# A change to a kernel

A Trainium2 kernel in raw Bass. Each change is traced through the code before it is run; then its result is given, and at the end why.

## The inputs

From the reference program:

~~~python
kernel_name = 'mk_audio_tower_d1_tok_audfeat2048_r4_dc79f2'
~~~

The reference program's inputs, by name, type and shape:

~~~text
x: float32 [32, 256, 512]
L0_tok_Wqkv: float32 [1536, 512]
L0_tok_b_qkv: float32 [1536]
L0_tok_Wout: float32 [512, 512]
L0_tok_b_out: float32 [512]
L0_attn_Wq: float32 [512, 512]
L0_attn_bq: float32 [512]
L0_attn_Wkv: float32 [512, 256]
L0_attn_bkv: float32 [256]
L0_attn_Wo: float32 [512, 512]
L0_attn_bo: float32 [512]
L0_ffn_router_w: float32 [8, 512]
L0_ffn_w1: float32 [8, 512, 256]
L0_ffn_w2: float32 [8, 512, 256]
L0_ffn_w3: float32 [8, 256, 512]
~~~

## The kernel

This version passes the check below. Parts that the changes do not touch are left out, as marked.

~~~python
import itertools
import numpy as np
import concourse.bass as bass
from concourse import mybir
from contextlib import ExitStack
F32, F32R, BF16, U32 = mybir.dt.float32, mybir.dt.float32r, mybir.dt.bfloat16, mybir.dt.uint32
ACT, ALU, AX = mybir.ActivationFunctionType, mybir.AluOpType, mybir.AxisListType
P = 128
D = 512
KT = D // P
NH, HD = 16, 32
NG = 4
SEG = 64
T = 32 * P
NTILE = T // P
PAIR = 2 * P
NPAIR = NTILE // 2
SCALE = 1.0 / float(np.sqrt(HD))
EPS = 1e-5
NE = 8
# ... lines 21 to 23 left out
XROW = D + 1 + NE
CAP = T + P
SPARE = NBLOCK - 2 * T // P
NSLOT = NE * CAP + SPARE * P
PICKS = 11
DIRECT = 27
# ... lines 30 to 36 stand in the diff
        sb = lambda name, shape, dt=F32: ctx.enter_context(nc.sbuf_tensor("a_" + name, shape, dt))
        sem = lambda name: ctx.enter_context(nc.semaphore("a_" + name))
        bank = [ctx.enter_context(nc.psum_tensor(f"a_bank{i}", [P, 512], F32)) for i in range(8)]
        w_stage, w_hi, w_lo = wa_parts
# ... lines 41 to 51 left out
        k_blk = sb("k_blk", [P, 4, KT, 2, SEG])
        v_blk = [sb(f"v_blk{a}", [P, 2, 8, 64]) for a in range(2)]
        neg_max = [sb(f"neg_max{a}", [P, NH]) for a in range(2)]
        probs = [sb(f"probs{a}", [P, NH, SEG]) for a in range(2)]
        probs_T = sb("probs_T", [P, 8, P])
        sums = [sb(f"sums{a}", [P, NH]) for a in range(2)]
        recip = [sb(f"recip{a}", [P, NH]) for a in range(2)]
# ... lines 59 to 65 stand in the diff
        early_in = sem("early_in")
        wb_in = [sem(f"wb_in{c}") for c in range(3)]
        wb_hi_done, wb_split = sem("wb_hi_done"), sem("wb_split")
        w_hi_done, w_split = sem("w_hi_done"), sem("w_split")
# ... lines 70 to 72 left out
        s_full, max_done, exp_done = sem("s_full"), sem("max_done"), sem("exp_done")
        pT_full, pT_taken = sem("pT_full"), sem("pT_taken")
        recip_done, probs_scaled = sem("recip_done"), sem("probs_scaled")
        pv_full, y_hi_done, y_lo_done = sem("pv_full"), sem("y_hi_done"), sem("y_lo_done")
# ... lines 77 to 83 stand in the diff
        his = [w_hi[:, :, c] for c in cuts] + [wo_hi[:, :, :]]
        los = [w_lo[:, :, c] for c in cuts] + [wo_lo[:, :, :]]
        block = ctx.enter_context(nc.Block(no_gpsimd_drain=True))
        @block.sync
        def _(sp):
            sp.dma_start(x_raw[:], x_pairs[0, 0:1].rearrange("o p k t -> (o p) k t")).then_inc(x_in, 16)
            for c in range(4):
                sp.dma_start(stage[c], wqkv[:, :, cuts[c]]).then_inc(w_in[c], 16)
                if c == 0:
                    sp.dma_start(bqk_raw[:], bqk).then_inc(consts_in, 16)
                    sp.dma_start(bv_sb[:], bv).then_inc(consts_in, 16)
                    sp.dma_start(bout_sb[:], bout).then_inc(consts_in, 16)
            sp.dma_start(stage[4], wout).then_inc(w_in[4], 16)
            for dst, src in early_loads:
                sp.dma_start(dst, src).then_inc(early_in, 16)
            def store(p, a):
# ... lines 100 to 106 stand in the diff
                sp.dma_start(x_raw[:], x_pairs[0, bass.ds(p, 1)].rearrange("o p k t -> (o p) k t")).then_inc(x_in, 16)
            load(1)
            sp.wait_ge(w_split, 4)
            for c in range(3):
                sp.dma_start(wb_parts[c][0], wb[c]).then_inc(wb_in[c], 16)
# ... lines 112 to 114 left out
            with sp.Fori(2, NPAIR - 1) as p:
# ... lines 116 to 120 left out
            for a in range(2):
                sp.wait_ge(h1_stored[a], 16 * (NPAIR - 2))
            sp.dma_start(next_h1, h1_dram[0:P, :]).then_inc(next_h1_in, 16)
            for p in (NPAIR - 2, NPAIR - 1):
# ... lines 125 to 127 left out
                store(p, 1)
            store_b(NPAIR - 1, 0)
            store_b(NPAIR - 1, 1)
# ... lines 131 to 139 stand in the diff
            def split(p):
                pool.wait_ge(x_in, 16 * (p + 1))
                pool.sem_inc(pool_held, 1)
                pool.tensor_copy(x_hi[:], x_raw[:]).then_inc(x_hi_done, 1)
                pool.wait_ge(x_hi_done, p + 1)
                pool.tensor_tensor(x_lo[:], x_raw[:], x_hi[:].bitcast(F32), ALU.subtract).then_inc(x_split, 1)
            def add_bo(p):
                for a in range(2):
                    pool.wait_ge(h1_done, 2 * p + a + 1)
                    if not isinstance(p, int) or p > 0:
                        pool.wait_ge(h1b_stored[a], 16 * p)
                    pool.sem_inc(pool_held, 1)
                    pool.tensor_tensor(h1b[a][:], h1[a][:], bo_sb[:], ALU.add).then_inc(h1b_done, 1)
            def load_chunk(c):
                pool.dma_start(chunk_raw, chunks[bass.ds(c, 1)].rearrange("o p n -> (o p) n")).then_inc(chunk_in, 16)
            def split_chunk(c, more):
# ... lines 156 to 161 left out
                pool.tensor_tensor(chunk_lo, chunk_raw, chunk_hi.bitcast(F32), ALU.subtract).then_inc(chunk_lo_done, 1)
                pool.wait_ge(chunk_lo_done, c + 1)
                pool.sem_inc(pool_held, 1)
                for half, src in enumerate((chunk_hi, chunk_lo)):
                    pool.dma_start(halves_dram[half, bass.ds(c, 1)].rearrange("o p n -> (o p) n"), src.bitcast(F32)).then_inc(chunk_stored, 16)
# ... lines 167 to 172 left out
            pool.wait_ge(early_in, 16 * len(early_loads))
            for c in range(2):
                raw, hi, lo = wb_parts[c]
# ... lines 176 to 178 left out
                pool.tensor_tensor(lo, raw, hi.bitcast(F32), ALU.subtract).then_inc(wb_split, 1)
            def prepare(p, first_chunk, count):
                pool.wait_ge(v_full, 2 * p)
                split(p)
                add_bo(p - 2)
                for k in range(count):
                    split_chunk(first_chunk + k, True)
            for p in range(2, 6):
                prepare(p, 3 * (p - 2), 3)
            with pool.Fori(6, NPAIR - 1) as p:
                prepare(p, 2 * p, 2)
# ... lines 190 to 196 stand in the diff
            for c in range(5):
                act.wait_ge(w_in[c], 16)
                nc.scalar.copy(his[c], stage[c]).then_inc(w_hi_done, 1)
            act.wait_ge(scaled_bias, 1)
            act.wait_ge(zeroed, 3)
            def take_qk(p):
                for i in range(2):
                    act.wait_ge(qk_full, 4 * p + i + 1)
                    for ft in (2 * i, 2 * i + 1):
                        last = nc.scalar.activation(q_T[:, ft, :], bank[i][:, (ft % 2) * PAIR:(ft % 2 + 1) * PAIR],
                                                    ACT.Identity, bias=bqk_sb[:, ft:ft + 1], scale=SCALE)
                    last.then_inc(q_taken, 1)
                for i in range(2):
                    act.wait_ge(qk_full, 4 * p + i + 3)
                    for ft in (2 * i, 2 * i + 1):
# ... lines 212 to 217 left out
            def exps(p, a, i):
# ... lines 219 to 222 left out
                last.then_inc(exp_done, 1)
            def y_high(p, a):
                act.wait_ge(pv_full, 2 * p + a + 1)
                nc.scalar.copy(y_hi[a][:].rearrange("p k t -> p (k t)"), bank[5][:]).then_inc(y_hi_done, 1)
            def iteration(p, new, old):
                if new:
                    take_qk(p)
                if old:
                    y_high(p - 1, 0)
                if new:
                    exps(p, 0, 0)
                if old:
                    y_high(p - 1, 1)
                if new:
                    exps(p, 0, 1)
                    exps(p, 1, 0)
                    exps(p, 1, 1)
# ... lines 240 to 246 stand in the diff
            nc.vector.memset(v_blk[1][:], 0.0).then_inc(zeroed, 1)
            dve.wait_ge(x_in, 16)
            nc.vector.tensor_copy(x_hi[:], x_raw[:]).then_inc(x_hi_done, 1)
            dve.wait_ge(x_hi_done, 1)
            nc.vector.tensor_tensor(x_lo[:], x_raw[:], x_hi[:].bitcast(F32), ALU.subtract).then_inc(x_split, 1)
            dve.wait_ge(consts_in, 16 * 3)
            nc.vector.tensor_scalar(bqk_sb[:, 0:4], bqk_raw[:, 0:4], SCALE, None, ALU.mult)
            nc.vector.tensor_copy(bqk_sb[:, 4:8], bqk_raw[:, 4:8]).then_inc(scaled_bias, 1)
            for c in range(5):
                dve.wait_ge(w_hi_done, c + 1)
                nc.vector.tensor_tensor(los[c], stage[c], his[c].bitcast(F32), ALU.subtract).then_inc(w_split, 1)
            dve.wait_ge(zeroed, 3)
            def take_probs_T(p, a):
                for i in range(2):
                    dve.wait_ge(pT_full, 4 * p + 2 * a + i + 1)
                    nc.vector.tensor_copy(probs_T[:, 4 * i:4 * i + 4, :].rearrange("p h q -> p (h q)"),
                                          bank[4 + i][:]).then_inc(pT_taken, 1)
            def take_v(p, a, old):
                dve.wait_ge(v_full, 2 * p + a + 1)
                if old:
                    dve.wait_ge(pv_full, 2 * p + a - 1)
                for s in range(2):
                    for r in range(2):
                        src = bank[6 + a][64 * s:64 * s + 64, :].rearrange("p (h r d) -> p r h d", r=2, d=HD)[:, r]
                        b = bv_sb[64 * s:64 * s + 64, :].rearrange("p (h r d) -> p r h d", r=2, d=HD)[:, r]
# ... lines 272 to 286 stand in the diff
                                        y_hi[a][:].rearrange("p k t -> p (k t)").bitcast(F32), ALU.subtract).then_inc(y_lo_done, 1)
            def maxima(p, a):
                for i in range(2):
                    dve.wait_ge(s_full, 4 * p + 2 * a + i + 1)
                    nc.vector.tensor_reduce(neg_max[a][:, 8 * i:8 * i + 8], bank[2 * a + i][:].rearrange("p (h k) -> p h k", k=SEG),
                                            AX.X, ALU.max, negate=True).then_inc(max_done, 1)
            def take_out(p, a, peeled):
                dve.wait_ge(out_full, 2 * p + a + 1)
                if not peeled:
                    dve.wait_ge(h1_stored[a], 16 * p)
                    dve.wait_ge(h1b_done, 2 * p + a - 1)
                nc.vector.tensor_tensor(h1[a][:], bank[6 + a][:], bout_sb[:], ALU.add).then_inc(h1_done, 1)
            def iteration(p, new, old, first_old=False):
                if old:
                    scale_probs(p - 1, 0)
                    take_probs_T(p - 1, 0)
                    scale_probs(p - 1, 1)
                if new:
                    take_v(p, 0, old)
                if old:
                    y_low(p - 1, 0)
                    take_probs_T(p - 1, 1)
                if new:
                    maxima(p, 0)
                    maxima(p, 1)
                if new:
                    take_v(p, 1, old)
                if old:
                    y_low(p - 1, 1)
                if old:
                    take_out(p - 1, 0, first_old)
# ... lines 318 to 326 stand in the diff
                pe.wait_ge(x_split, p + 1)
                for i in range(4):
                    if first:
                        pe.wait_ge(w_split, min(i, 2) + 1)
                    else:
                        pe.wait_ge(exp_done, 4 * (p - 1) + i + 1)
                    for half in range(2):
                        e = (2 * i + half) * P
                        dst = bank[i][:, half * PAIR:(half + 1) * PAIR]
                        n = 0
                        for kt in range(KT):
                            for w, x in ((w_hi, x_hi), (w_hi, x_lo), (w_lo, x_hi)):
                                last = nc.tensor.matmul(dst, w[:, kt, e:e + P], x[:, kt, :], start=n == 0, stop=n == 3 * KT - 1)
                                n += 1
                    last.then_inc(qk_full, 1)
            def project_v(p, a, first):
                if first:
                    pe.wait_ge(w_split, 4)
                if not first:
                    pe.wait_ge(h1_done, 2 * (p - 1) + a - 1) if not isinstance(p, int) or p > 1 else None
# ... lines 347 to 353 left out
            def transpose_probs(p, a, peeled):
                if not peeled or a:
                    pe.wait_ge(y_lo_done, 2 * p + a)
                for i in range(2):
                    pe.wait_ge(probs_scaled, 4 * p + 2 * a + i + 1)
                    for hp in range(4 * i, 4 * i + 4):
                        last = nc.tensor.transpose(bank[4 + i][:, (hp % 4) * P:(hp % 4 + 1) * P],
                                                   probs[a][:, 2 * hp:2 * hp + 2, :].rearrange("p h k -> p (h k)"), ident[:])
                    last.then_inc(pT_full, 1)
            def scores(p, a):
# ... lines 364 to 366 left out
                for ft in range(KT):
                    for s in range(2):
                        for i in range(2):
                            r = slice(64 * i, 64 * i + 64)
                            last = nc.tensor.matmul(bank[2 * a + i][64 * s:64 * s + 64, ft * P:(ft + 1) * P],
                                                    q_T[r, ft, a * P + s * SEG:a * P + (s + 1) * SEG],
# ... lines 373 to 386 stand in the diff
                if new:
                    pe.wait_ge(v_taken, 2 * (p + 1) + a + 1)
                pe.wait_ge(w_split, 5)
                pe.wait_ge(y_lo_done, 2 * p + a + 1)
                n = 0
                for ft in range(KT):
                    for y, w in ((y_hi[a], wo_hi), (y_hi[a], wo_lo), (y_lo[a], wo_hi)):
                        last = nc.tensor.matmul(bank[6 + a][:], y[:, ft, :], w[:, ft, :], start=n == 0, stop=n == 3 * KT - 1)
                        n += 1
                last.then_inc(out_full, 1)
            def iteration(p, new, old, first_old=False):
                if new:
                    project_qk(p, not old)
                if old:
                    transpose_probs(p - 1, 0, first_old)
# ... lines 402 to 408 stand in the diff
                    transpose_probs(p - 1, 1, first_old)
                if new:
# ... lines 411 to 417 stand in the diff
            pe.wait_ge(early_in, 16 * len(early_loads))
# ... lines 419 to 425 stand in the diff
         "top": [sb(f"top{k}", [P, 4]) for k in range(2)], "hit": sb("hit", [P, 4, NE]), "hit_m8": sb("hit_m8", [P, 4, NE]),
         "choice": sb("choice", [P, 4]), "onehot": sb("onehot", [P, 4, 2, NE]), "rest": sb("rest", [P, 4, NE]),
         "gap": sb("gap", [P, 4]), "exp_gap": sb("exp_gap", [P, 4]), "denom": sb("denom", [P, 4]), "w": sb("w", [P, 4, 2]),
# ... lines 429 to 431 left out
    for n in ("prepared", "logits_taken", "picked", "gap_done", "chosen_done", "exp_gap_done", "ranked", "slot_steps", "ranks_taken", "w0_done", "weight_steps",
              "weighed", "xn2_stored", "pads_in"):
        r[n] = ctx.enter_context(nc.semaphore("r_" + n))
    r["held"] = held
    for n in ("xrow_in", "scattered"):
        r[n] = [ctx.enter_context(nc.semaphore(f"r_{n}{i}")) for i in range(4)]
    return r
def first_tile(c):
    if isinstance(c, int):
# ... lines 441 to 477 left out
def first_of_equals(nc, dve, r, m8, c, k):
    js = places(c)
    dve.wait_ge(r["picked"], PICKS * c + 6 * k + 2)
    nc.vector.tensor_tensor(r["hit_m8"][:, js], r["hit"][:, js], over_places(m8, c), ALU.mult).then_inc(r["picked"], 1)
    dve.wait_ge(r["picked"], PICKS * c + 6 * k + 3)
    nc.vector.tensor_reduce(r["choice"][:, js], r["hit_m8"][:, js], AX.X, ALU.min).then_inc(r["picked"], 1)
def mark_choice(nc, dve, r, logits, m8, c, k):
# ... lines 485 to 489 left out
    if k == 0:
        dve.wait_ge(r["picked"], PICKS * c + 5)
        nc.vector.scalar_tensor_tensor(r["rest"][:, js], r["onehot"][:, js, 0], -3e38, scores_for(r, logits, c, 0), ALU.mult, ALU.add).then_inc(r["picked"], 1)
    else:
        if some(c):
            dve.wait_ge(r["exp_gap_done"], c)
        nc.vector.tensor_tensor(r["gap"][:, js], r["top"][1][:, js], r["top"][0][:, js], ALU.subtract).then_inc(r["gap_done"], 1)
def mark_both(nc, dve, r, c):
# ... lines 498 to 501 left out
    nc.vector.tensor_tensor(r["chosen"][:, js], r["onehot"][:, js, 0], r["onehot"][:, js, 1], ALU.add).then_inc(r["chosen_done"], 1)
# ... lines 503 to 521 left out
        last = nc.tensor.matmul(ranks[:, (j + 1) * NE:(n + 1) * NE], r["ones"][:], r["chosen"][:, js.start + j].unsqueeze(1).to_broadcast([P, n - j, NE]),
                                start=False, stop=j == n - 1)
    last.then_inc(r["ranked"], 1)
def take_ranks(nc, dve, r, ranks, c):
# ... lines 526 to 528 left out
    nc.vector.tensor_tensor(r["slot_e"][:, js], ranks[:, 0:n * NE].rearrange("p (j e) -> p j e", e=NE), r["base"][:].unsqueeze(1).to_broadcast([P, n, NE]), ALU.add).then_inc(r["slot_steps"], 1)
    dve.wait_ge(r["slot_steps"], 4 * c + 1)
    nc.vector.tensor_tensor(r["base"][:], r["base"][:], ranks[:, n * NE:(n + 1) * NE], ALU.add).then_inc(r["ranks_taken"], 1)
def pick_slots(nc, dve, r, c):
    js = places(c)
    n = js.stop - js.start
    nc.vector.tensor_tensor(r["pick"][:, js], r["onehot"][:, js], r["slot_e"][:, js].unsqueeze(2).to_broadcast([P, n, 2, NE]), ALU.mult).then_inc(r["slot_steps"], 1)
    dve.wait_ge(r["slot_steps"], 4 * c + 2)
    nc.vector.tensor_reduce(r["slot_f"][:, js], r["pick"][:, js], AX.X, ALU.add).then_inc(r["slot_steps"], 1)
def first_weights(nc, dve, r, c):
    js = places(c)
    dve.wait_ge(r["exp_gap_done"], c + 1)
    nc.vector.tensor_scalar(r["denom"][:, js], r["exp_gap"][:, js], 1.0, None, ALU.add).then_inc(r["slot_steps"], 1)
    dve.wait_ge(r["slot_steps"], 4 * c + 4)
    nc.vector.reciprocal(r["w"][:, js, 0], r["denom"][:, js]).then_inc(r["w0_done"], 1)
def expert_weights(pool, r, tok, c, sent):
# ... lines 545 to 553 left out
    pool.tensor_tensor(r["w"][:, js, 1], r["w"][:, js, 0], r["exp_gap"][:, js], ALU.mult).then_inc(r["weight_steps"], 1)
    pool.tensor_copy(r["xrows"][:, rows, D], tok[:, bass.ds(first_tile(c), n)])
    pool.wait_ge(r["weight_steps"], 2 * c + 1)
    pool.tensor_tensor(r["w_e"][:, js], r["onehot"][:, js], r["w"][:, js].unsqueeze(3).to_broadcast([P, n, 2, NE]), ALU.mult).then_inc(r["weight_steps"], 1)
    pool.wait_ge(r["weight_steps"], 2 * c + 2)
    pool.tensor_tensor(r["xrows"][:, rows, D + 1:], r["w_e"][:, js, 0], r["w_e"][:, js, 1], ALU.add).then_inc(r["weighed"], 1)
def scatter_rows(pool, r, xs_dram, c, j, landed):
# ... lines 561 to 566 left out
    for k in range(2):
        pool.indirect_dma_start(xs_dram, bass.IndirectOffsetOnAxis(r["slot_u"][:, j, k:k + 1], 0), r["xrows"][:, row], None).then_inc(r["scattered"][j], 16)
def load_rows(sp, r, xn_dram, t, j, sent):
    sp.wait_ge(r["xn2_stored"], 16 * (t + 1))
    sp.sem_inc(r["held"], 1)
    if sent is not None:
        sp.wait_ge(r["scattered"][j], sent)
        sp.sem_inc(r["held"], 1)
    sp.dma_start(r["xrows"][:, j, 0:D], xn_dram[bass.ds(t * P, P), :]).then_inc(r["xrow_in"][j], 16)
# ... lines 576 to 582 stand in the diff
        sem = lambda name: ctx.enter_context(nc.semaphore("b_" + name))
        bank = [ctx.enter_context(nc.psum_tensor(f"b_bank{i}", [P, 512], F32)) for i in range(8)]
        (_, wq_hi, wq_lo), (_, wkv_hi, wkv_lo), (wo_stage, _, _) = wb_parts
        wo_hi, wo_lo = sb("wo_hi", [P, KT, D], F32R), sb("wo_lo", [P, KT, D], F32R)
        ident, mask_f, cos_sb, sin_sb, bq_sb, bk_sb, bv_sb, router_sb, part_sum = (small[n] for n in ("ident", "mask", "cos", "sin", "bq", "bk", "bv_col", "router", "part_sum"))
# ... lines 588 to 596 left out
        qT, kT = sb("qT", [P, 4, P]), sb("kT", [P, P])
        neg_max, sums, recip = sb("neg_max", [P, NH]), sb("sums", [P, NH]), sb("recip", [P, NH])
        probs = sb("probs", [P, NG, 4, P])
# ... lines 600 to 607 stand in the diff
        parts = sb("parts", [P, P])
        zeroed, consts_16 = sem("zeroed"), sem("consts_16")
        tables_in, consts_in = sem("tables_in"), r["pads_in"]
# ... lines 611 to 619 left out
        s_full, max_done, exp_done = sem("s_full"), sem("max_done"), sem("exp_done")
        recip_done, spread, rT_full, rT_taken = (sem(n) for n in ("recip_done", "spread", "rT_full", "rT_taken"))
        pT_full, pT_taken, pv_full = sem("pT_full"), sem("pT_taken"), sem("pv_full")
        y_done, y_hi_done, y_lo_done, wo_full = sem("y_done"), sem("y_hi_done"), sem("y_lo_done"), sem("wo_full")
# ... lines 624 to 629 left out
        block = ctx.enter_context(nc.Block(no_gpsimd_drain=True))
        @block.sync
        def _(sp):
            def load_h1(t):
                sp.wait_ge(xn1_done, t)
                sp.dma_start(h1, h1_dram[bass.ds(t * P, P), :]).then_inc(h1_in, 16)
            def load_residual(t):
                if not known(t) or t > 0:
                    sp.wait_ge(h2_done, t)
                sp.dma_start(resid[:], h1b_dram[bass.ds(t * P, P), :]).then_inc(resid_in, 16)
            def store_h2(t):
                sp.wait_ge(h2_done, t + 1)
                sp.dma_start(h2_dram[bass.ds(t * P, P), :], h2[:]).then_inc(h2_stored, 16)
            def store_xn2(t):
                sp.wait_ge(xn2_done, t + 1)
# ... lines 645 to 650 stand in the diff
                sp.dma_start(dst, src).then_inc(tables_in, 16)
            sp.dma_start(*w3_load).then_inc(consts_in, 16)
            load_h1(2)
            load_h1(3)
            def iteration(t, more_h1):
                store_h2(t - 2)
                load_residual(t - 1)
                if more_h1:
                    load_h1(t + 2)
                if not known(t) or t - 2 < DIRECT:
                    store_xn2(t - 2)
            def known_rows(t):
                load_rows(sp, r, xn_dram, t, (t + 1) % 4, sent_from(t))
            iteration(2, True)
            sp.dma_start(h2_dram[T:T + 3 * P, :], pads[:, 0:D]).then_inc(consts_in, 16)
            for j in range(SPARE):
                sp.dma_start(xs_dram[NE * CAP + j * P:NE * CAP + (j + 1) * P, :], pads[(j % 2) * P:(j % 2 + 1) * P, :]).then_inc(consts_in, 16)
# ... lines 668 to 684 left out
            sp.wait_ge(tables_in, 16 * len(tables))
# ... lines 686 to 688 left out
        def _(pool):
# ... lines 690 to 701 left out
            def spread_recip(t):
                pool.wait_ge(recip_done, t + 1)
                pool.sem_inc(pool_held, 1)
                pool.tensor_copy(recip_d[:].rearrange("p j g d -> p g j d"),
                                 recip[:].rearrange("p (g j) -> p g j", j=4).unsqueeze(3).to_broadcast([P, NG, 4, HD])).then_inc(spread, 1)
            def move_v(t):
                pool.wait_ge(v_taken, t + 1)
                if not known(t) or t > 0:
                    pool.wait_ge(pv_full, t)
                pool.sem_inc(pool_held, 1)
                pool.tensor_copy(v[:], v_next[:]).then_inc(v_moved, 1)
            def iteration(i, new, mid, late, next_norm):
                if next_norm:
                    rstd(i + 1, var1, rstd1, var1_done, rstd1_done)
                if new:
                    rotate(i)
                if mid:
                    spread_recip(i - 1)
                if late:
                    rstd(i - 2, var2, rstd2, var2_done, rstd2_done)
                if new:
                    move_v(i)
# ... lines 724 to 726 left out
            pool.wait_ge(tables_in, 16 * len(tables))
            pool.memset(r["ones"][:], 1.0).then_inc(r["prepared"], 1)
            pool.memset(r["chosen"][:, 4], 0.0).then_inc(r["prepared"], 1)
            pool.tensor_copy(r["before_16"][:], small["before"][:]).then_inc(r["prepared"], 1)
            pool.tensor_copy(r["base"][:], small["slot_base"][:]).then_inc(r["prepared"], 1)
# ... lines 732 to 767 left out
        def _(act):
            nc.scalar.copy(ident_16[:], ident[:])
            nc.scalar.copy(mask_16[:], mask_f[:]).then_inc(consts_16, 1)
            nc.scalar.copy(wo_hi[:], wo_stage).then_inc(w_hi_done, 1)
            def xT_high(t):
                act.wait_ge(xT_full, t + 1)
                nc.scalar.copy(xT_hi[:].rearrange("p k t -> p (k t)"), bank[4][:]).then_inc(xT_hi_done, 1)
            def take_v(t):
                act.wait_ge(k_taken, t + 1)
                if not known(t) or t > 0:
                    act.wait_ge(v_moved, t)
                nc.scalar.copy(v_next[:], bank[5][:, P:2 * P]).then_inc(v_taken, 1)
            def take_qT_kT(t):
# ... lines 781 to 783 left out
                nc.scalar.copy(kT[:], bank[6][:, 0:P]).then_inc(kT_taken, 1)
            def take_logits(t):
                act.wait_ge(logits_full, t + 1)
                nc.scalar.copy(logits[:, bass.ds(t * NE, NE)], bank[6][:, P:P + NE]).then_inc(logits_taken, 1)
# ... lines 788 to 795 left out
            def take_probs_T(t):
                for g in range(NG):
                    act.wait_ge(pT_full, 4 * t + g + 1)
                    nc.scalar.copy(probs_T[:, g, :], bank[g][:]).then_inc(pT_taken, 1)
# ... lines 800 to 802 left out
            def y_high(t):
                act.wait_ge(y_done, t + 1)
                nc.scalar.activation(y_hi[:].rearrange("p j t -> p (j t)"), y[:], ACT.Identity, bias=bv_sb[:]).then_inc(y_hi_done, 1)
# ... lines 806 to 808 left out
            def iteration(i, new, mid, routed, next_norm):
                if routed:
                    take_xn2_T(i - 3)
                if mid:
                    exps(i - 1, (3,))
                if new:
                    take_v(i)
                if mid:
                    take_probs_T(i - 1)
                    take_recip_T(i - 1)
                if new:
                    take_qT_kT(i)
                if next_norm:
                    xT_high(i + 1)
                if routed:
                    take_logits(i - 3)
                if mid:
                    y_high(i - 1)
                if new:
                    exps(i, (0, 1, 2))
# ... lines 829 to 851 left out
        def _(dve):
# ... lines 853 to 889 left out
            def maxima(t):
                for g in range(NG):
                    dve.wait_ge(s_full, 4 * t + g + 1)
                    nc.vector.tensor_reduce(neg_max[:, 4 * g:4 * g + 4], bank[g][:].rearrange("p (j k) -> p j k", j=4),
                                            AX.X, ALU.max, negate=True).then_inc(max_done, 1)
# ... lines 895 to 898 left out
            def y_low(t):
                dve.wait_ge(y_hi_done, t + 1)
                nc.vector.scalar_tensor_tensor(y_lo[:].rearrange("p j t -> p (j t)"), y[:], bv_sb[:],
                                               y_hi[:].rearrange("p j t -> p (j t)").bitcast(F32), ALU.add, ALU.subtract).then_inc(y_lo_done, 1)
# ... lines 903 to 1000 left out
        def _(pe):
            pe.wait_ge(consts_16, 1)
            def three_products(dst, parts):
                n, count = 0, 3 * len(parts)
# ... lines 1005 to 1054 left out
            def transpose_probs(t):
                for g in range(NG):
                    pe.wait_ge(exp_done, 4 * t + g + 1)
                    for j in range(4):
                        last = nc.tensor.transpose(bank[g][:, j * P:(j + 1) * P], probs[:, g, j], ident[:])
                    last.then_inc(pT_full, 1)
# ... lines 1061 to 1069 left out
            def weigh_values(t):
                pe.wait_ge(pT_taken, 4 * (t + 1))
                pe.wait_ge(v_moved, t + 1)
                if not known(t) or t > 1:
                    pe.wait_ge(parts_taken, t - 1)
                else:
                    pe.wait_ge(k_taken, t + 2)
                    pe.wait_ge(v_taken, t + 2)
                for g in range(NG):
                    last = nc.tensor.matmul(bank[5][g * HD:(g + 1) * HD, :], v[:, g * HD:(g + 1) * HD], probs_T[:, g, :], start=True, stop=True)
                last.then_inc(pv_full, 1)
            def project_out(t):
                pe.wait_ge(w_split, 1)
                pe.wait_ge(y_lo_done, t + 1)
                if not known(t) or t > 1:
                    pe.wait_ge(logits_taken, t - 1)
                if not known(t) or t < NTILE - 2:
                    pe.wait_ge(q_taken, t + 3)
                if known(t) and t == NTILE - 2:
                    pe.wait_ge(r["ranks_taken"], 7)
                if known(t) and t == NTILE - 1:
                    pe.wait_ge(h2_done, t)
                three_products(bank[6][:], [(y_hi[:, j], y_lo[:, j], wo_hi[:, j], wo_lo[:, j]) for j in range(4)]).then_inc(wo_full, 1)
# ... lines 1093 to 1119 left out
            def iteration(i, new, mid, late, routed, next_norm):
                if new:
                    project(i)
                if routed:
                    transpose_xn2(i - 3)
                if late:
                    project_out(i - 2)
                if routed:
                    route(i - 3, new)
                if mid:
                    transpose_probs(i - 1)
                    transpose_recip(i - 1, new)
                if new:
                    transpose_qk(i)
                if mid:
                    weigh_values(i - 1)
                if next_norm:
                    transpose_x(i + 1)
                if new:
                    mask(i)
                if routed:
                    add_parts(i - 3, new)
                if new:
                    scores(i)
# ... lines 1144 to 1148 left out
            def count(i, c):
# ... lines 1150 to 1171 left out
def routed_experts(nc, logits, r, halves_dram, halves, halves_in, w3, small, xn_dram, xs_dram, pads, out_dram):
    ctx = ExitStack()
    with ctx:
        sb = lambda name, shape, dt=F32: ctx.enter_context(nc.sbuf_tensor("d_" + name, shape, dt, side="right"))
        sem = lambda name: ctx.enter_context(nc.semaphore("d_" + name))
        bank = [ctx.enter_context(nc.psum_tensor(f"d_bank{i}", [P, 512], F32)) for i in range(8)]
        ident, expert_m8, up_to, slot_base, tok, col, block_at, others_all = (small[n] for n in ("ident", "expert_m8", "up_to", "slot_base", "tok", "col", "block_at", "others_all"))
# ... lines 1179 to 1181 left out
        count, count_i, nblk_i, nblk = sb("count", [P, NE]), sb("count_i", [P, NE], I32), sb("nblk_i", [P, NE], I32), sb("nblk", [P, NE])
# ... lines 1183 to 1247 left out
            def iteration(b, k, up, down, nxt, more):
                if down:
                    take_hidden(b - 1)
                if up:
                    gate_of(b, k % 2)
                if nxt:
                    take_x(b + 1)
                if more:
                    load_block(b + 3, (k + 3) % 4)
# ... lines 1257 to 1308 left out
        def _(dve):
# ... lines 1310 to 1346 left out
            def weigh(b, par, slot):
# ... lines 1348 to 1355 left out
                V.tensor_scalar(y[par][:], bank[6 + par][:], wg[par][:], None, ALU.mult).then_inc(y_done, 1)
            def iteration(b, k, up, down, nxt):
                if up:
                    hidden_of(b, k % 2)
                if nxt:
                    x_low(b + 1)
                if down:
                    weigh(b - 1, (k + 1) % 2, (k + 3) % 4)
# ... lines 1364 to 1410 left out
            def iteration(b, k, is_up, is_down, nxt, e_before=None):
                e = expert_of(b) if is_up else None
                if is_down:
                    transpose_hidden(b - 1, (k + 1) % 2)
                if is_up:
                    up(b, k % 2, e)
                if nxt:
                    transpose_x(b + 1, (k + 1) % 4)
                if is_down:
                    down(b - 1, (k + 1) % 2, e_before)
                return e
# ... lines 1422 to 1458 left out
SMALL = {"ident": [P, P], "mask": [P, 4, P], "part_sum": [P, NE], "cos": [P, HD], "sin": [P, HD], "bq": [P, D], "bk": [P, P], "bv_col": [P, 1], "bo": [P, D], "router": [P, KT, HD]}
TABLES = {"before": [P, P], "expert_m8": [P, NE], "expert_id": [P, NE], "up_to": [P, NE, NE], "slot_base": [P, NE], "tok": [P, NTILE],
          "col": [P, NBLOCK], "block_at": [P, NBLOCK], "others_all": [P, NBLOCK]}
def build(nc, a, out):
    h1_dram = nc.dram_tensor("h1_dram", (T, D), F32).ap()
    h1b_dram = nc.dram_tensor("h1b_dram", (T, D), F32).ap()
    xn_dram = nc.dram_tensor("xn_dram", (T, D), F32).ap()
    xs_dram = nc.dram_tensor("xs_dram", (NSLOT, XROW), F32).ap()
    with ExitStack() as ctx:
        base = (nc.sbuf_base + 31) // 32 * 32
        arena = ctx.enter_context(nc.sbuf_tensor("weights_arena", [P, 4 * W], F32))
        small = {n: ctx.enter_context(nc.sbuf_tensor("small_" + n, shape, F32, side="right")) for n, shape in {"ident": [P, P], **TABLES}.items()}
# ... lines 1471 to 1473 left out
        wb_parts = [
# ... lines 1475 to 1478 left out
        wa_parts = (in_arena(raw, 3 * D), over_arena("wqkv_hi", 0, 3 * D)[:], over_arena("wqkv_lo", W, 3 * D)[:])
# ... lines 1480 to 1482 left out
        halves_dram = nc.dram_tensor("halves_dram", (2, NTILE, P, D), F32).ap()
        w3 = arena[:, 0:NE * EXP3]
        halves = nc.alloc_sbuf_tensor_at("halves", [P, NE, 2, EXP12], F32R, offset=base + 4 * NE * EXP3)[:]
        assert NE * EXP3 + 3 * D <= 2 * W and NE * (EXP3 + 2 * EXP12) * 4 <= nc.sbuf_usable_end - base
        loads = lambda names: [(small[n][:], a[n]) for n in names]
        attention_ctx = ExitStack()
        small.update({n: attention_ctx.enter_context(nc.sbuf_tensor("small_" + n, shape, F32)) for n, shape in SMALL.items() if n != "ident"})
# ... lines 1490 to 1503 stand in the diff
def laid_out(x, L0_tok_Wqkv, L0_tok_b_qkv, L0_tok_Wout, L0_tok_b_out, L0_attn_Wq, L0_attn_bq, L0_attn_Wkv, L0_attn_bkv,
             L0_attn_Wo, L0_attn_bo, L0_ffn_router_w, L0_ffn_w1, L0_ffn_w2, L0_ffn_w3):
    c = np.ascontiguousarray
    by_rows = lambda w: c(np.asarray(w).reshape(KT, P, -1).transpose(1, 0, 2))
    repeated = lambda b: c(np.broadcast_to(np.asarray(b), (P, b.shape[0])))
    x_T = np.asarray(x).reshape(2 * NTILE, SEG, 2, D).transpose(2, 3, 0, 1).reshape(2, KT, P, NPAIR, PAIR)
# ... lines 1510 to 1514 left out
    return {
        "x_pairs": c(x_T.transpose(0, 3, 2, 1, 4)),
        "wqkv": by_rows(L0_tok_Wqkv.T),
# ... lines 1518 to 1542 left out
~~~

## The check

Each version is built for the chip and then run in the instruction-level simulator with its race detector on. The run must end, and the outputs must be finite and agree with the reference within bounds. A version can fail by a data race, a semaphore race, a deadlock, NaN or inf, wrong values, a read of memory that it has not written, or a refusal by the build. The simulator fills memory that was never written with NaN and refuses most reads of bytes that still belong to an earlier tile.

## Change 1, to the kernel above

~~~diff
--- before.py
+++ after.py
@@ -30,7 +30,7 @@
 W = KT * 3 * D
 EXP12 = KT * D
 EXP3 = 2 * D
-def dilated_attention(nc, x_pairs, wqkv, bqk, bv, wout, bout, bo_sb, h1_dram, h1b_dram, h1_stored, h1_out, next_h1, wa_parts, ident, early_loads, wb, wb_parts,
+def dilated_attention(nc, x_pairs, wqkv, bqk, bv, wout, bout, bo_sb, h1_dram, h1b_dram, h1_stored, h1b_stored, h1_out, h1b, next_h1, wa_parts, ident, early_loads, wb, wb_parts,
                       chunks, chunk_parts, halves_dram, held):
     ctx = ExitStack()
     with ctx:
@@ -59,7 +59,7 @@
         y_hi = [sb(f"y_hi{a}", [P, KT, P], F32R) for a in range(2)]
         y_lo = [sb(f"y_lo{a}", [P, KT, P], F32R) for a in range(2)]
         h1 = h1_out
-        h1b = [sb(f"h1b{a}", [P, D]) for a in range(2)]
+        last_probs_T = sb("last_probs_T", [P, 8, P])
         chunk_raw, chunk_hi, chunk_lo = chunk_parts
         consts_in, zeroed, scaled_bias = sem("consts_in"), sem("zeroed"), sem("scaled_bias")
         w_in = [sem(f"w_in{c}") for c in range(5)]
@@ -77,7 +77,7 @@
         out_full, h1_done = sem("out_full"), sem("h1_done")
         next_h1_in = sem("next_h1_in")
         pool_held = pe_held = held
-        h1b_done, h1b_stored = sem("h1b_done"), [sem(f"h1b_stored{a}") for a in range(2)]
+        h1b_done, last_taken = sem("h1b_done"), sem("last_taken")
         chunk_in, chunk_hi_done, chunk_lo_done, chunk_stored = sem("chunk_in"), sem("chunk_hi_done"), sem("chunk_lo_done"), sem("chunk_stored")
         cuts = [slice(0, PAIR), slice(PAIR, D), slice(D, 2 * D), slice(2 * D, 3 * D)]
         stage = [w_stage[:, :, c] for c in cuts] + [wo_stage[:, :, :]]
@@ -100,7 +100,10 @@
                 sp.wait_ge(h1_done, 2 * p + a + 1)
                 sp.dma_start(h1_dram[bass.ds((2 * p + a) * P, P), :], h1[a][:]).then_inc(h1_stored[a], 16)
             def store_b(p, a):
-                sp.wait_ge(h1b_done, 2 * p + a + 1)
+                if isinstance(p, int) and p == NPAIR - 1:
+                    sp.wait_ge(last_taken, 3 + a)
+                else:
+                    sp.wait_ge(h1b_done, 2 * p + a + 1)
                 sp.dma_start(h1b_dram[bass.ds((2 * p + a) * P, P), :], h1b[a][:]).then_inc(h1b_stored[a], 16)
             def load(p):
                 sp.wait_ge(x_split, p)
@@ -131,9 +134,6 @@
             sp.wait_ge(next_h1_in, 16)
             sp.wait_ge(early_in, 16 * len(early_loads))
             sp.wait_ge(wb_in[2], 16)
-            for a in range(2):
-                sp.wait_ge(h1_stored[a], 16 * NPAIR)
-                sp.wait_ge(h1b_stored[a], 16 * NPAIR)
         @block.gpsimd
         def _(pool):
             pool.memset(k_blk[:], 0.0).then_inc(zeroed, 1)
@@ -190,7 +190,6 @@
             prepare(NPAIR - 1, 2 * (NPAIR - 1), 1)
             add_bo(NPAIR - 2)
             split_chunk(NTILE - 1, False)
-            add_bo(NPAIR - 1)
             pool.wait_ge(chunk_stored, 2 * 16 * NTILE)
         @block.scalar
         def _(act):
@@ -240,7 +239,13 @@
             iteration(0, True, False)
             with act.Fori(1, NPAIR) as p:
                 iteration(p, True, True)
-            iteration(NPAIR, False, True)
+            last = NPAIR - 1
+            y_high(last, 0)
+            for i in range(2):
+                act.wait_ge(pT_full, 4 * last + 3 + i)
+                nc.scalar.copy(last_probs_T[:, 4 * i:4 * i + 4, :].rearrange("p h q -> p (h q)"), bank[i][:]).then_inc(last_taken, 1)
+            act.wait_ge(pv_full, 2 * last + 2)
+            nc.scalar.copy(y_hi[1][:].rearrange("p k t -> p (k t)"), bank[2][:]).then_inc(y_hi_done, 1)
         @block.vector
         def _(dve):
             nc.vector.memset(v_blk[0][:], 0.0).then_inc(zeroed, 1)
@@ -272,15 +277,21 @@
                         last = nc.vector.tensor_tensor(v_blk[a][64 * r:64 * r + 64, s, :, HD * r:HD * r + HD],
                                                        src, b, ALU.add)
                 last.then_inc(v_taken, 1)
+            def scale_half(p, a, i):
+                n = 4 * p + 2 * a + i + 1
+                hs = slice(8 * i, 8 * i + 8)
+                dve.wait_ge(exp_done, n)
+                nc.vector.reciprocal(recip[a][:, hs], sums[a][:, hs]).then_inc(recip_done, 1)
+                dve.wait_ge(recip_done, n)
+                nc.vector.tensor_tensor(probs[a][:, hs, :], probs[a][:, hs, :],
+                                        recip[a][:, hs].unsqueeze(2).to_broadcast([P, 8, SEG]), ALU.mult).then_inc(probs_scaled, 1)
             def scale_probs(p, a):
                 for i in range(2):
-                    n = 4 * p + 2 * a + i + 1
-                    hs = slice(8 * i, 8 * i + 8)
-                    dve.wait_ge(exp_done, n)
-                    nc.vector.reciprocal(recip[a][:, hs], sums[a][:, hs]).then_inc(recip_done, 1)
-                    dve.wait_ge(recip_done, n)
-                    nc.vector.tensor_tensor(probs[a][:, hs, :], probs[a][:, hs, :],
-                                            recip[a][:, hs].unsqueeze(2).to_broadcast([P, 8, SEG]), ALU.mult).then_inc(probs_scaled, 1)
+                    scale_half(p, a, i)
+            def add_bo(p, a):
+                dve.wait_ge(h1_done, 2 * p + a + 1)
+                dve.wait_ge(h1b_stored[a], 16 * p)
+                nc.vector.tensor_tensor(h1b[a][:], h1[a][:], bo_sb[:], ALU.add).then_inc(last_taken, 1)
             def y_low(p, a):
                 dve.wait_ge(y_hi_done, 2 * p + a + 1)
                 nc.vector.tensor_tensor(y_lo[a][:].rearrange("p k t -> p (k t)"), bank[5][:],
@@ -318,9 +329,34 @@
                     take_out(p - 1, 1, first_old)
             iteration(0, True, False)
             iteration(1, True, True, True)
-            with dve.Fori(2, NPAIR) as p:
+            with dve.Fori(2, NPAIR - 1) as p:
                 iteration(p, True, True)
-            iteration(NPAIR, False, True)
+            last = NPAIR - 1
+            scale_probs(last - 1, 0)
+            take_probs_T(last - 1, 0)
+            scale_probs(last - 1, 1)
+            take_v(last, 0, True)
+            y_low(last - 1, 0)
+            take_probs_T(last - 1, 1)
+            maxima(last, 0)
+            maxima(last, 1)
+            take_v(last, 1, True)
+            y_low(last - 1, 1)
+            scale_half(last, 0, 0)
+            take_out(last - 1, 0, False)
+            scale_half(last, 0, 1)
+            take_out(last - 1, 1, False)
+            take_probs_T(last, 0)
+            scale_half(last, 1, 0)
+            y_low(last, 0)
+            scale_half(last, 1, 1)
+            take_out(last, 0, False)
+            dve.wait_ge(y_hi_done, 2 * last + 2)
+            nc.vector.tensor_tensor(y_lo[1][:].rearrange("p k t -> p (k t)"), bank[2][:],
+                                    y_hi[1][:].rearrange("p k t -> p (k t)").bitcast(F32), ALU.subtract).then_inc(y_lo_done, 1)
+            add_bo(last, 0)
+            take_out(last, 1, False)
+            add_bo(last, 1)
         @block.tensor
         def _(pe):
             def project_qk(p, first):
@@ -373,14 +409,14 @@
                                                     k_blk[r, 2 * a + s, ft, :, :].rearrange("p h k -> p (h k)"), start=True, stop=True)
                             if ft == KT - 1 and s == 1:
                                 last.then_inc(s_full, 1)
-            def weigh_values(p, a):
-                pe.wait_ge(pT_taken, 4 * p + 2 * a + 2)
+            def weigh_values(p, a, dst, probs_T, taken, count):
+                pe.wait_ge(taken, count)
                 pe.wait_ge(v_taken, 2 * p + a + 1)
                 for ft in range(KT):
                     for r in range(2):
                         for s in range(2):
                             c = ft * P + s * SEG
-                            last = nc.tensor.matmul(bank[5][64 * r:64 * r + 64, c:c + SEG], v_blk[a][:, s, 2 * ft + r, :],
+                            last = nc.tensor.matmul(dst[64 * r:64 * r + 64, c:c + SEG], v_blk[a][:, s, 2 * ft + r, :],
                                                     probs_T[:, 4 * r + ft, s * SEG:(s + 1) * SEG], start=True, stop=True)
                 last.then_inc(pv_full, 1)
             def project_out(p, a, new):
@@ -402,7 +438,7 @@
                 if new:
                     project_v(p, 0, not old)
                 if old:
-                    weigh_values(p - 1, 0)
+                    weigh_values(p - 1, 0, bank[5], probs_T, pT_taken, 4 * (p - 1) + 2)
                 if new:
                     project_v(p, 1, not old)
                 if old:
@@ -411,7 +447,7 @@
                     scores(p, 0)
                     scores(p, 1)
                 if old:
-                    weigh_values(p - 1, 1)
+                    weigh_values(p - 1, 1, bank[5], probs_T, pT_taken, 4 * (p - 1) + 4)
                     project_out(p - 1, 0, new)
                     project_out(p - 1, 1, new)
             iteration(0, True, False)
@@ -419,7 +455,20 @@
             iteration(1, True, True, True)
             with pe.Fori(2, NPAIR) as p:
                 iteration(p, True, True)
-            iteration(NPAIR, False, True)
+            def transpose_last(i):
+                pe.wait_ge(probs_scaled, 4 * last + 3 + i)
+                for hp in range(4 * i, 4 * i + 4):
+                    t = nc.tensor.transpose(bank[i][:, (hp % 4) * P:(hp % 4 + 1) * P],
+                                            probs[1][:, 2 * hp:2 * hp + 2, :].rearrange("p h k -> p (h k)"), ident[:])
+                t.then_inc(pT_full, 1)
+            last = NPAIR - 1
+            transpose_probs(last, 0, False)
+            weigh_values(last, 0, bank[5], probs_T, pT_taken, 4 * last + 2)
+            transpose_last(0)
+            project_out(last, 0, False)
+            transpose_last(1)
+            weigh_values(last, 1, bank[2], last_probs_T, last_taken, 2)
+            project_out(last, 1, False)
 def routing_state(nc, ctx, held):
     sb = lambda name, shape, dt=F32: ctx.enter_context(nc.sbuf_tensor("r_" + name, shape, dt, side="right"))
     r = {"before_16": sb("before_16", [P, P], BF16), "ones": sb("ones", [P, P], BF16), "base": sb("base", [P, NE]),
@@ -576,7 +625,7 @@
 def load_half(engine, halves, halves_dram, halves_in, e, half):
     engine.dma_start(halves[:, e, half].rearrange("p (k n) -> p k n", k=KT),
                      halves_dram[half, e * KT:(e + 1) * KT].rearrange("k p n -> p k n")).then_inc(halves_in[e], 16)
-def causal_attention(nc, h1_dram, h1b_dram, h1, h1_stored, wb_parts, small, h2_dram, xn_dram, logits, tables, w3_load, r, xs_dram, pads, halves, halves_dram, halves_in):
+def causal_attention(nc, h1_dram, h1b_dram, h1, h1_stored, h1b_stored, h1b, wb_parts, small, h2_dram, xn_dram, logits, tables, w3_load, r, xs_dram, pads, halves, halves_dram, halves_in):
     ctx = ExitStack()
     with ctx:
         sb = lambda name, shape, dt=F32: ctx.enter_context(nc.sbuf_tensor("b_" + name, shape, dt))
@@ -600,8 +649,7 @@
         probs_T = sb("probs_T", [P, NG, 4 * P])
         recip_d, recip_T = sb("recip_d", [P, 4, NG, HD]), sb("recip_T", [P, 4 * P])
         y, y_hi, y_lo = sb("y", [P, 4 * P]), sb("y_hi", [P, 4, P], F32R), sb("y_lo", [P, 4, P], F32R)
-        resid = sb("resid", [P, D])
-        h2 = sb("h2", [P, D])
+        resid, h2 = h1b
         stats2, mv2, var2, rstd2 = sb("stats2", [P, 6]), sb("mv2", [P, 2]), sb("var2", [P, 1]), sb("rstd2", [P, 1])
         xn2 = sb("xn2", [P, D])
         xn2_T = sb("xn2_T", [P, KT, P])
@@ -645,6 +693,7 @@
                 sp.dma_start(xn_dram[bass.ds(t * P, P), :], xn2[:]).then_inc(xn2_stored, 16)
             for a in range(2):
                 sp.wait_ge(h1_stored[a], 16 * NPAIR)
+                sp.wait_ge(h1b_stored[a], 16 * NPAIR)
             load_h1(1)
             load_residual(0)
             for dst, src in tables:
@@ -1490,14 +1539,16 @@
         h1_out = [attention_ctx.enter_context(nc.sbuf_tensor(f"h1_out{i}", [P, D], F32)) for i in range(2)]
         next_h1 = attention_ctx.enter_context(nc.sbuf_tensor("next_h1", [P, D], F32))[:]
         held = ctx.enter_context(nc.semaphore("held"))
+        h1b_out = [attention_ctx.enter_context(nc.sbuf_tensor(f"h1b_out{i}", [P, D], F32)) for i in range(2)]
         h1_stored = [ctx.enter_context(nc.semaphore(f"h1_stored{i}")) for i in range(2)]
+        h1b_stored = [ctx.enter_context(nc.semaphore(f"h1b_stored{i}")) for i in range(2)]
         with nc.sbuf_tensor("chunk_lo", [P, D], F32R) as chunk_lo:
-            dilated_attention(nc, a["x_pairs"], a["wqkv"], a["bqk"], a["bv"], a["wout"], a["bout"], small["bo"], h1_dram, h1b_dram, h1_stored, h1_out, next_h1,
+            dilated_attention(nc, a["x_pairs"], a["wqkv"], a["bqk"], a["bv"], a["wout"], a["bout"], small["bo"], h1_dram, h1b_dram, h1_stored, h1b_stored, h1_out, h1b_out, next_h1,
                               wa_parts, small["ident"], loads(SMALL), (a["wq"], a["wkv"], a["wo"]), wb_parts, a["w12"], chunk_parts + (chunk_lo[:],), halves_dram, held)
         logits = ctx.enter_context(nc.sbuf_tensor("logits", [P, NTILE * NE], F32, side="right"))
         r = routing_state(nc, ctx, held)
         halves_in = [ctx.enter_context(nc.semaphore(f"halves_in{e}")) for e in range(NE)]
-        causal_attention(nc, h1_dram, h1b_dram, next_h1, h1_stored, wb_parts, small, out, xn_dram, logits, loads(TABLES),
+        causal_attention(nc, h1_dram, h1b_dram, next_h1, h1_stored, h1b_stored, h1b_out, wb_parts, small, out, xn_dram, logits, loads(TABLES),
                          (w3.rearrange("p (e n) -> p e n", e=NE), a["w3"].rearrange("e p n -> p e n")), r, xs_dram, a["pads"], halves, halves_dram, halves_in)
         attention_ctx.close()
         routed_experts(nc, logits, r, halves_dram, halves, halves_in, w3, small, xn_dram, xs_dram, a["pads"], out)
~~~

### Trace

1. The diff in order.
 - `dilated_attention` gains `h1b_stored` and `h1b`. The local `h1b` goes and `last_probs_T` [P, 8, P] arrives.
 - Semaphore `last_taken` is new, and `h1b_stored` moves to `build`.
 - SP: `store_b(15, a)` waits on `last_taken` 3 + a. The closing waits on `h1_stored` and `h1b_stored` go.
 - Pool: `add_bo(NPAIR - 1)` goes.
 - ACT: its tail is written out, with copies from banks 0, 1 and 2.
 - DVE: `scale_half` and `add_bo` are new. The loop stops before 15, and pair 15 plus the tail are written out.
 - PE: `weigh_values` takes dst, source and semaphore. The tail is written out with `transpose_last` into banks 0 and 1, and PV into bank 2.
 - Causal phase: `resid, h2 = h1b`, and SP also waits on `h1b_stored`.
 - `build`: `h1b_out` and `h1b_stored` are created.

2. Constants: T = 4096, NTILE = 32, NPAIR = 16, last = 15. DVE ran pairs 0, 1 and 2..15, then the drain. Now it runs 0, 1, 2..14, then pair 15 unrolled. The unrolled list repeats `scale_probs(14,0)`, `take_probs_T(14,0)`, `scale_probs(14,1)`, `take_v(15,0)`, `y_low(14,0)`, `take_probs_T(14,1)`, both `maxima`, `take_v(15,1)`, `y_low(14,1)`. Nothing from the old body is missing; `scale_half(15,0,·)` is interleaved with `take_out(14,·)`.

3. Can `scale_half(15,0,0)` block DVE before `take_out(14,0)`? It needs `exp_done` 61. ACT issues `exps(15,0,0)` before `y_high(14,1)`, and DVE has already passed `y_low(14,1)`, which waited `y_hi_done` 30. So that exp was issued earlier. For 62, `exps(15,0,1)` needs the maxima, which precede it. The inner waits of `exps` are left out. PE in trip 15 reaches `project_out(14,·,True)` with `v_taken` 31 and 32, both already given. No cycle here.

4. The tail by hand, PE against its suppliers.
 - `transpose_probs(15,0,False)`: `y_lo_done` 30, `probs_scaled` 61 and 62; gives `pT_full` 61, 62.
 - DVE `take_probs_T(15,0)` gives `pT_taken` 61, 62. `weigh_values(15,0)` waits 4*15+2 = 62 and gives `pv_full` 31.
 - `transpose_last(0)` waits `probs_scaled` 63, from `scale_half(15,1,0)`, placed before `y_low(15,0)`; gives `pT_full` 63.
 - `project_out(15,0)` waits `y_lo_done` 31. ACT's `y_high(15,0)` runs on `pv_full` 31, before its waits for 63 and 64.
 - `transpose_last(1)` waits 64, placed before `take_out(15,0)`; ACT's copies make `last_taken` 1 and 2.
 - `weigh_values(15,1)` waits 2 and gives `pv_full` 32. ACT copies bank 2 (`y_hi_done` 32), DVE makes `y_lo_done` 32, and `project_out(15,1)` gives `out_full` 32.
 Every wait is met by an earlier or independent instruction.

5. Are banks 0, 1 and 2 free? Scores of pair 15 tile 0 are in banks 0 and 1, tile 1 in 2 and 3. `probs_scaled` 63 follows `exp_done` 63, and ACT issued both `exps(15,0,·)` before `exps(15,1,0)`, so banks 0 and 1 were read; the maxima precede those exps. Bank 2 was read by `exps(15,1,0)`, behind the same count. PE writes it only at `last_taken` 2, then ACT reads it at `pv_full` 32, then DVE at `y_hi_done` 32. The Trainium skill's PSUM page makes even two readers on one bank and quadrant collide; these three are chained by semaphores.

6. Bank 5: `transpose_probs(15,0)` waits `y_lo_done` 30, and the later transposes no longer touch it, so `y_low(15,0)` may read it undisturbed. Bank 6: `project_out(15,0,False)` has no `v_taken` wait. Could it overwrite sums that `take_out(14,0)` still reads? It needs `y_lo_done` 31, and DVE issues that `y_low` after both `take_out(14,·)`. Their `h1_done` is not what PE waits on, but VectorE's queue is strict FIFO and its next op starts after the pipe drains. Bank 7 waits for 32, later still.

7. Buffers. `last_probs_T` is written by ACT in both halves before PE reads it at 2. `y_hi[1]` and `y_lo[1]` had as last reader `project_out(14,1)`, which precedes `pv_full` 32 on PE. `probs_T` had as last reader `weigh_values(14,1)`, which precedes the transposes giving 61. Inputs are legal: one PSUM tensor per DVE instruction, and 4-byte PSUM outputs from PE.

8. `last_taken` has two writers, ACT then DVE. Could DVE's first increment stand in for ACT's second? `add_bo(15,0)` comes after DVE's wait for `y_hi_done` 32, which requires `pv_full` 32, which required `last_taken` 2. Counts 3 and 4 are therefore DVE's alone, in queue order. No ambiguity.

9. `h1b` handover. DVE `add_bo(15,0)` waits `h1_done` 31 and `h1b_stored[0]` 240 = 15 full stores; store 16 cannot start until count 3. Does SP reach `store_b(14,0)` without needing `take_out(15,1)`? Lines 125 to 127 are left out, but they sit before `store(p,1)`, and after that loop only pair 15's `store_b` calls remain, so pair 14's come before `store(15,1)`. Pool's `add_bo(14)` gives `h1b_done` 29 and 30, which meet `take_out(15,a)`'s 29 + a. `bo_sb` reaches DVE through Pool's `early_in` wait, then `h1b_done`, then the store.

10. Removed SP waits: last stores may outlive the block. Their sources `h1_out` and `h1b_out` belong to `attention_ctx`, and the semaphores to `build`, so neither is freed. The causal SP waits 256 on all four before `load_h1(1)` and `load_residual(0)`. The first `resid` write thus follows the stores out of both `h1b` buffers. `h2` is written on DVE in lines left out; the residual sum needs `resid_in`, which lies behind those waits.

11. Python names: `last` is bound in each engine function before the closure `transpose_last` runs; helpers bind their own `last`. The `probs_T` parameter shadows the buffer and receives it. Old calls with pairs up to 15 pass `bank[5]` and the old counts 4(p-1)+2 and +4.

12. Space: the first phase grows by 4096 bytes (`last_probs_T` replaces the local `h1b`, and `h1b_out` is added). The causal phase is level. The whole total cannot be formed, since several allocations are left out. The printed buffers do not show an overflow. Whether `halves` loads in the causal phase depend on buffer addresses is likewise not printed.

13. Weighing: no fault follows from the printed lines. The riskiest new access is PE's write of bank 2 with ACT and DVE reading it, closed by `pe.wait_ge(taken, count)` at `last_taken` 2 and `dve.wait_ge(y_hi_done, 2 * last + 2)`. The remaining risk is space or an unseen early write of `h2`. The forecast is a pass.

Verdict before the run: it passes the check (chance of passing: 83 in 100).

### Result

The version passed the check.

## Why change 1 passed

A near version failed with a semaphore race:

~~~text
SemaphoreRace: DVE (I-972) increments semaphore 142:a_h1b_done from 30 to 31 and is not ordered after SP (I-168)'s wait for it >= 30, which can be met by Pool (I-508) (incremented it to 30) and also by this update: on hardware the wait may pass after either.
~~~

From that version to this one:

~~~diff
--- before.py
+++ after.py
@@ -101,5 +101,8 @@
                 sp.dma_start(h1_dram[bass.ds((2 * p + a) * P, P), :], h1[a][:]).then_inc(h1_stored[a], 16)
             def store_b(p, a):
-                sp.wait_ge(h1b_done, 2 * p + a + 1)
+                if isinstance(p, int) and p == NPAIR - 1:
+                    sp.wait_ge(last_taken, 3 + a)
+                else:
+                    sp.wait_ge(h1b_done, 2 * p + a + 1)
                 sp.dma_start(h1b_dram[bass.ds((2 * p + a) * P, P), :], h1b[a][:]).then_inc(h1b_stored[a], 16)
             def load(p):
@@ -289,5 +292,5 @@
                 dve.wait_ge(h1_done, 2 * p + a + 1)
                 dve.wait_ge(h1b_stored[a], 16 * p)
-                nc.vector.tensor_tensor(h1b[a][:], h1[a][:], bo_sb[:], ALU.add).then_inc(h1b_done, 1)
+                nc.vector.tensor_tensor(h1b[a][:], h1[a][:], bo_sb[:], ALU.add).then_inc(last_taken, 1)
             def y_low(p, a):
                 dve.wait_ge(y_hi_done, 2 * p + a + 1)
~~~

The rule comes from the message: each wait's count must be reachable only through the increments it is meant for. The easiest place to break it was the move of pair 15's `add_bo` from Pool to DVE.

In the near version DVE's `add_bo(last, 0)` incremented `h1b_done`. Apart from DVE's own `h1_done`, it waits only for `h1b_stored[0]` at 240, so for pair 14's first store. Nothing makes SP pass pair 14's second wait, `h1b_done` >= 30, before that increment. `take_out(last, 0, False)` needs only 29. If Pool stands at 29, DVE's update can give 30 and SP may store `h1b[1]` before Pool writes it. That is the message's pair: DVE's 30 to 31 against SP's wait for 30.

Here `add_bo` ends in `.then_inc(last_taken, 1)`, and pair 15's store runs `sp.wait_ge(last_taken, 3 + a)`. Pool is again the only engine that raises `h1b_done`.

`last_taken` also has two producers, but they are ordered. PE passes its wait for 2, then raises `pv_full` to 32; ACT copies bank 2 and raises `y_hi_done` to 32; DVE passes `dve.wait_ge(y_hi_done, 2 * last + 2)` and only later makes 3 and 4.

The trace in hindsight. The forecast was right. Step 8 decided it: it orders ACT's counts 1 and 2 before DVE's 3 and 4. Step 9 gives the counts around `h1b_done` but never says that sharing it would have raced.

Step 6 is false in "its next op starts after the pipe drains": the Trainium skill's VectorE page says that a next op that is not held starts earlier. PE's wait for `y_lo_done` 31 and VectorE's strict FIFO order remain from that step; the simulator accepted the order of bank 6, and that settles nothing about the chip.

Steps 3, 9, 10 and 12 lean on left-out lines: the waits in `exps`, SP's last loop, the write of `h2`, and the space total. The pass settles the space doubt and, in the simulator, the early write of `h2`.

To carry over. When the last trip of a producer moves to another engine, check that its increment cannot meet an older wait on the same semaphore, the other buffer's wait included. If a separate semaphore is shared by two engines, trace the chain from the first count's waiter, or from the increments which that wait counts, to the second engine's increment.
